# A change to a kernel

A Trainium2 kernel in raw Bass. Each change is traced through the code before it is run; then its result is given, and at the end why.

## The kernel

This version passes the check below. Parts that the changes do not touch are left out, as marked.

~~~python
from contextlib import ExitStack
import numpy as np
import concourse.bass as bass
from concourse import mybir
F32 = mybir.dt.float32
U8 = mybir.dt.uint8
ACT = mybir.ActivationFunctionType
ALU = mybir.AluOpType
AX = mybir.AxisListType
T, B, D = 112, 16, 256
N = T * B
S2, CD = 375, 192
# ... lines 13 to 23 left out
class Signal:
    def __init__(self, sem, base=HEAD):
        self.sem, self.base = sem, base
    def at(self, n):
        return self.sem, self.base + n
    def advance(self, n):
        self.base += n
class Chain:
    def __init__(self, eng, signal):
        self.eng, self.counter, self.n, self.start = eng, signal, 0, 0
    def link(self, ins):
        ins.then_inc(self.counter.sem, 1)
        self.n += 1
        self.eng.wait_ge(*self.counter.at(self.start + self.n))
# ... lines 38 to 41 left out
        self.per, self.done = per, self.start + self.n
# ... lines 43 to 47 left out
    def close(self):
        self.counter.advance(self.start + self.n)
class Core:
    def __init__(self, nc, ctx):
        self.nc, self.signals, self.tiles = nc, {}, 0
        self.X = ctx.enter_context(nc.sbuf_tensor("X", [T, B * D], F32))
        self.XT = ctx.enter_context(nc.sbuf_tensor("XT", [KP, 2, N], F32))
        self.ident = ctx.enter_context(nc.sbuf_tensor("ident", [KP, KP], F32))
        self.ps = ctx.enter_context(nc.psum_tensor("ps", [KP, 8, 512], F32))
        self.spark, self.sparks = ctx.enter_context(nc.sbuf_tensor("spark", [1, 64], F32)), 0
        for name in SIGNALS:
            self.signals[name] = Signal(ctx.enter_context(nc.semaphore(name)))
        for name in FROM_ZERO:
            self.signals[name] = Signal(ctx.enter_context(nc.semaphore(name)), 0)
    def tile(self, ctx, name, shape, dtype=F32):
        self.tiles += 1
        return ctx.enter_context(self.nc.sbuf_tensor(f"{name}_{self.tiles}", shape, dtype))
    def __getitem__(self, name):
        return self.signals[name]
    def advance(self, **events):
        for name, n in events.items():
            self.signals[name].advance(n)
# ... lines 70 to 72 left out
    def x(self, b):
        return self.X[:, bass.ds(b * D, D)]
SIGNALS = ["vec_step", "act_step", "pool_step",
           "pack_in", "const_in", "ctx_in0", "ctx_in1", "exp_in0", "exp_in1", "toep_in0", "toep_in1",
           "x_in", "x_out", "stats_done", "rstd_done", "norm_done", "norm_tr", "norm_ev",
# ... lines 78 to 85 stand in the diff
           "pv_mm", "ot_ev", "wo_mm", "res_done", "mask_done", "job_mm", "job_out", "ri_done",
# ... lines 87 to 93 stand in the diff
    def view(field, parts=None):
        off, p, cols = layout[field]
        return tile[0:(parts or p), off:off + cols]
# ... lines 97 to 99 left out
def layer_norm(k, pack=None, keep=None, rms_w=None, source=None, plain=True, ahead=None,
               meanwhile=None):
    nc = k.nc
    src = source if source is not None else k.X
    with ExitStack() as ctx:
        sb = lambda n, s: k.tile(ctx, n, s, F32)
# ... lines 106 to 111 left out
        xn = sb("ln_xn", [T, 4, D])
# ... lines 113 to 117 left out
        with nc.Block(no_gpsimd_drain=True) as block:
            @block.sync
            def _(sp):
                if pack is not None:
                    tile, dram, total = pack
                    h = total // 2
                    sp.dma_start(tile[:, 0:h], dram[:, 0:h]).then_inc(k["pack_in"].sem, 16)
                    sp.dma_start(tile[:, h:total], dram[:, h:total]).then_inc(k["pack_in"].sem, 16)
                    if ahead is not None:
                        ahead(sp)
                    sp.wait_ge(*k["pack_in"].at(32))
# ... lines 129 to 177 left out
            def _(g):
                for n in range(4 if two_pows else 2):
                    cols = slice(n % 2 * HB, (n % 2 + 1) * HB)
                    out = rstd if n < 2 else both
                    g.wait_ge(*stats.at(n + 1))
                    g.tensor_tensor(out[:, cols], tmp[:, cols], half[:, cols], ALU.pow).then_inc(rdone.sem, 1)
                if meanwhile is not None:
                    meanwhile(g)
            @block.tensor
            def _(pe):
                with pe.Fori(0, B // 4) as i:
                    for u in range(4):
                        pe.wait_ge(*ndone.at(4 * i + u + 1))
                        pe.wait_ge(*nev.at(4 * i + u - 3))
                        for c in range(2):
                            last = pe.transpose(k.ps[0:KP, u, c * T:(c + 1) * T], xn[:, u, c * KP:(c + 1) * KP],
                                                k.ident[0:T, 0:T])
                        last.then_inc(ntr.sem, 1)
# ... lines 196 to 212 left out
        k.advance(pack_in=32 if pack is not None else 0, stats_done=4 if two_pows else 2,
                  rstd_done=4 if two_pows else 2, norm_done=B, norm_tr=B, norm_ev=B)
def feed_forward(k, name, dram, layout, experts, rows, hidden, gated, act_fn, gates=None, src=None):
    nc = k.nc
    src = k.XT if src is None else src
    ring = min(hidden, 4)
# ... lines 219 to 221 left out
    pairs = max(experts // 2, 1)
# ... lines 223 to 326 left out
        k.advance(up_mm=n * hidden, up_act=n * hidden, up_used=n * hidden if gated else 0, down_mm=n,
                  down_added=n * GB, exp_in0=16 * ((experts + 1) // 2), exp_in1=16 * (experts // 2))
def router(k, E, w, bias, gates, mode):
    nc = k.nc
    with ExitStack() as ctx:
        sb = lambda n, s: k.tile(ctx, n, s, F32)
# ... lines 333 to 341 left out
        n_g = 1 if mode == "topk_sum" else E
        g3 = gates[:, :].rearrange("p (e b) -> p b e", b=B)
        with nc.Block(no_gpsimd_drain=True) as block:
# ... lines 345 to 375 left out
            def _(v):
# ... lines 377 to 404 left out
                else:
# ... lines 406 to 411 left out
                    else:
                        ch.link(v.tensor_tensor(ex[:, :, :], ex[:, :, :],
                                                inv[:, :].unsqueeze(2).broadcast_to([T, B, E]), ALU.mult))
# ... lines 415 to 457 stand in the diff
    gates = k.tile(ctx, name + "_gates", [T, spec["experts"] * B], F32)
    layer_norm(k, pack=(tile, dram, lay["_total"]))
    if spec["mode"] == "fixed":
        fixed_gates(k, gates, p("b2"))
    else:
        E = lay["router"][2] // 2
# ... lines 464 to 466 left out
    elay, edram = packs[name + "_experts"]
    feed_forward(k, name, edram, elay, spec["experts"], KP, spec["hidden"], spec["gated"], spec["act"], gates)
def fixed_gates(k, gates, b2):
    nc = k.nc
    logits = [0.0, 100.0, 0.0, 0.0]
    E = len(logits)
    with ExitStack() as ctx:
        sb = lambda n, s: k.tile(ctx, n, s, F32)
        ex = sb("fg_ex", [T, E])
        sm = sb("fg_sum", [T, 1])
        gT = sb("fg_gT", [E, T])
        br = sb("fg_b", [T, D])
        with nc.Block(no_gpsimd_drain=True) as block:
# ... lines 480 to 499 left out
            def _(act):
                act.wait_ge(*k["gate_v"].at(1))
                act.activation(ex[:, :], ex[:, :], ACT.Exp).then_inc(k["gate_a"].sem, 1)
                act.wait_ge(*k["gt_tr"].at(1))
                act.activation(gT[:, :], k.ps[0:E, 4, 0:T], ACT.Copy).then_inc(k["gt_ev"].sem, 1)
            @block.tensor
            def _(pe):
                pe.wait_ge(*k["gate_v"].at(2))
                pe.transpose(k.ps[0:E, 4, 0:T], ex[:, :], k.ident[0:T, 0:T]).then_inc(k["gt_tr"].sem, 1)
                pe.wait_ge(*k["gt_ev"].at(1))
                pe.matmul(k.ps[0:T, 6, 0:D], gT[:, :], b2, start=True, stop=True).then_inc(k["gb_mm"].sem, 1)
        k.advance(gate_v=2, gate_a=1, gt_tr=1, gt_ev=1, gb_mm=1)
# ... lines 512 to 517 left out
KT = 128
PICKS = 2
def token_tiles(E):
    return (PICKS * N + E * (KT - 1)) // KT
# ... lines 522 to 531 stand in the diff
    with ExitStack() as ctx:
        sb = lambda n, sh: k.tile(ctx, n, sh, F32)
        earlier, ones = sb("earlier", [T, T]), sb("ones", [T, T])
        chosen, slot, hit = sb("chosen", [T, E, B]), sb("slot_f", [T, E, B]), sb("hit", [T, E, B])
        total, sums = sb("total", [T, E, B]), sb("sums", [T, 2, E, B])
# ... lines 537 to 548 stand in the diff
                g.wait_ge(*s["rg_const"].at(1))
                g.affine_select(out=earlier[:, :], in_=ones[:, :], compare_op=ALU.is_gt, fill=0.0, base=0,
                                pattern=[[1, T]], channel_multiplier=-1).then_inc(s["rg_const"].sem, 1)
            @block.tensor
            def _(pe):
                pe.wait_ge(*s["rg_const"].at(2))
                pe.wait_ge(*s["rg_chosen"].at(1))
                pe.matmul(k.ps[0:T, 0, 0:E * B], earlier[:, :], flat(chosen), start=True, stop=True)
                pe.matmul(k.ps[0:T, 1, 0:E * B], ones[:, :], flat(chosen), start=True, stop=True).then_inc(
                    s["rg_counted"].sem, 1)
            @block.vector
            def _(v):
                ch = Chain(v, s["vec_step"])
                v.tensor_scalar(flat(chosen), gates[:, :], 0.0, None, ALU.is_gt).then_inc(s["rg_chosen"].sem, 1)
                v.wait_ge(*s["rg_chosen"].at(1))
# ... lines 564 to 593 left out
                ch.link(v.tensor_scalar(pick[:, 0, :], pick[:, 0, :], none, None, ALU.add))
                ch.link(v.scalar_tensor_tensor(hit[:, :, :], slot[:, :, :], 1.0, chosen[:, :, :], ALU.add,
                                               ALU.mult))
# ... lines 597 to 603 stand in the diff
                    ch.link(v.tensor_tensor(hit[:, :, :], hit[:, :, :], g3, ALU.mult))
# ... lines 605 to 629 stand in the diff
    first_cols = 2 * wide
    assert layout["w1"] == (0, KP, first_cols) and wide == 1024 and NT % 2 == 1
    rest = total - first_cols
    o2, ob = (layout[f][0] - first_cols for f in ("w2", "b1"))
    with ExitStack() as ctx:
        sb = lambda n, sh: k.tile(ctx, name + "_" + n, sh, F32)
        xs, xT = sb("xs", [KT, 2, D]), sb("xsT", [KP, 2, 2, KT])
# ... lines 637 to 642 left out
        x_in, y_out = [s["rg_in0"], s["rg_in1"]], [s["rg_out0"], s["rg_out1"]]
        def expert(eng, t):
            return nc.values_load(route.expert[0:1, bass.ds(t, 1)], engines=[eng], min_val=0,
# ... lines 646 to 689 stand in the diff
                    pe.wait_ge(*x_in[u].at(8 * (t - u) + 16))
                    pe.wait_ge(*s["rg_xT"].at(t - 1))
                    for c in range(2):
                        last = pe.transpose(k.ps[:, 4 + u, c * KT:(c + 1) * KT], xs[:, u, c * KP:(c + 1) * KP],
                                            k.ident[:, :])
                    last.then_inc(s["rg_turned"].sem, 1)
                def first_product(t, u):
                    pe.wait_ge(*s["rg_xT"].at(t + 1))
                    pe.wait_ge(*w_in[u].at(8 * (t - u) + 16))
                    pe.wait_ge(*s["rg_hT"].at(t - 1))
# ... lines 700 to 705 left out
                        last.then_inc(s["rg_up"].sem, 1)
# ... lines 707 to 714 left out
                    last.then_inc(s["rg_down"].sem, 1)
# ... lines 716 to 726 left out
            def _(act):
# ... lines 728 to 731 left out
                        s["rg_xT"].sem, 1)
                def step(t, u):
# ... lines 734 to 736 left out
                    if gated:
                        act.wait_ge(*s["rg_hT"].at(t))
                    else:
                        act.wait_ge(*s["rg_down"].at(t - 1))
                    for m in range(hidden):
                        if m == 4:
                            act.wait_ge(*s["rg_up"].at(2 * t + 2))
# ... lines 744 to 746 left out
                    last.then_inc(s["rg_first" if gated else "rg_hT"].sem, 1)
                copy_tokens(0, 0)
                in_turn(act, step)
            @block.vector
# ... lines 751 to 757 stand in the diff
                        copy_y(t - 1, 1 - u)
                    if gated:
                        e = expert(mybir.EngineType.DVE, t)
                        v.wait_ge(*s["rg_first"].at(t + 1))
                        v.wait_ge(*s["rg_up"].at(2 * t + 2))
                        v.wait_ge(*s["rg_down"].at(t - 1))
                        for m in range(hidden):
                            last = v.scalar_tensor_tensor(hT[:, u, m, :], k.ps[:, 2 * u + 1, m * KT:(m + 1) * KT],
                                                          weights[:, bass.ds(e * rest + (ob + 4 + m), 1)],
                                                          first[:, m, :], ALU.add, ALU.mult)
# ... lines 768 to 803 stand in the diff
    tile, p = pack_tile(k, ctx, name + "_pack", lay)
    elay, edram = packs[name + "_experts"]
    elay = dict(elay, _experts=E)
    first_cols, total = elay["w1"][2], elay["_total"]
    rest = total - first_cols
    weights = k.tile(ctx, name + "_weights", [KP, E * rest])
    gates = k.tile(ctx, name + "_gates", [T, E * B])
    xn = k.tile(ctx, name + "_xn", [T, B * D])
    route = Routing(k, ctx, E)
    def load_experts(sp):
        for e in range(E):
# ... lines 815 to 831 stand in the diff
    tile, p = pack_tile(k, ctx, name + "_pack", lay)
    pack = {f: p(f) for f in lay if f != "_total"}
    C = H * dh // KP
# ... lines 835 to 837 left out
    R = max(dh, 32)
    E = R // dh
# ... lines 840 to 842 left out
    TURNS = B // 2
# ... lines 844 to 847 left out
    sb = lambda n, sh, d=F32: k.tile(ctx, name + "_" + n, sh, d)
    src = sb("src", [KP, 2, 2, S2])
    KT = sb("kT", [KP, 2, C, S2])
# ... lines 851 to 871 left out
                         .broadcast_to([T, B * S2])).then_inc(s["x_in"].sem, 16)
    def constants(g):
        ch = Chain(g, s["pool_step"])
# ... lines 875 to 885 left out
    k.advance(pool_step=constants.links)
    if W == 4:
        places = {(0, "a"): ("K", 0), (0, "b"): ("K", 1), (1, "a"): ("O", 0), (1, "b"): ("Q", 0),
                  (2, "b"): ("V", 0), (3, "a"): ("V", 1), (3, "b"): ("V", 2)}
    else:
        places = {(0, "a"): ("K", 0), (0, "b"): ("K", 1), (1, "a"): ("K", 2), (1, "b"): ("K", 3),
                  (2, "a"): ("O", 0), (2, "b"): ("Q", 0), (3, "a"): ("V", 0), (3, "b"): ("V", 1),
                  (3, "c"): ("V", 2)}
    by_vector = ("K", "Q", "V", "O")
    TURN, OUT = 2, 3
    order = list(places.values())
# ... lines 897 to 910 left out
        if (p, at) not in places:
# ... lines 912 to 938 left out
        def _(sp):
            for b in (2, 3):
                sp.wait_ge(*job_mm.at(prepared(b - 2, J_V)))
                load_context(sp, b, b % 2)
            with sp.Fori(2, TURNS) as i:
                for u in range(2):
                    sp.wait_ge(*job_mm.at(prepared(i * 2 + u - 2, J_V)))
                    load_context(sp, i * 2 + u, u)
# ... lines 947 to 1190 left out
    k.advance(sc_mm=units, sc_read=units if clamp else 0, max_done=units * HALVES, exp_done=units, ri_done=units,
              prob_done=units, pt_mm=units * KN, pt_ev_a=units * KN, pv_mm=units // E, ot_ev=B, job_mm=B * JN, job_out=B * JN,
              x_in=16 if mask else 0, mask_done=B if mask else 0, ctx_in0=TURNS * 16, ctx_in1=TURNS * 16,
              pool_step=1 if "bo" in pack else 0)
def self_attention(k, ctx, name, packs):
    nc, s = k.nc, k.signals
    lay, dram = packs[name]
    tile, p = pack_tile(k, ctx, name + "_pack", lay)
    wq, wk, wv, wo = (chunks(p(n), 2) for n in ("wq", "wk", "wv", "wo"))
    sb = lambda n, sh: k.tile(ctx, name + "_" + n, sh, F32)
    UH, U, TURNS = 8, 4, B // 2
    TURN, OUT = 2, 3
    xs = sb("xs", [KP, 2, 2, T])
    KT = sb("kT", [KP, 2, 2, T])
# ... lines 1205 to 1213 left out
        ch = Chain(g, s["pool_step"])
# ... lines 1215 to 1221 left out
    k.advance(pool_step=3)
# ... lines 1223 to 1394 left out
    k.advance(sc_mm=units, max_done=units, exp_done=units, ri_done=units, prob_done=units, pt_mm=2 * units,
              pt_ev_a=2 * units, pv_mm=B, ot_ev=B, job_mm=3 * B, job_out=3 * B, xs_copied=B, pool_step=1)
# ... lines 1397 to 1416 left out
        f.update(qs=parity_scale(dh))
# ... lines 1418 to 1426 left out
    f.update(bq=columns(w["bq"]), bk=columns(w["bk"]), bv=on_rows(w["bv"]), bo=on_rows(w["bo"]),
             hm=columns(np.repeat(w["head_mask"], 16)), qs=parity_scale(16))
    return {name: packed(f)}
def sub_l3_xattn(k, ctx, name, packs):
    nc = k.nc
    lay, dram = packs[name]
# ... lines 1433 to 1436 left out
    sb = lambda n, sh: k.tile(ctx, name + "_" + n, sh, F32)
# ... lines 1438 to 1443 left out
    k.advance(pool_step=1)
    qT = sb("qT", [KP, 2, 2, T])
    KT = sb("kT", [KP, 2, 2, S2])
# ... lines 1447 to 1451 left out
    TURNS = B // 2
    with nc.Block(no_gpsimd_drain=True) as block:
        @block.sync
        def _(sp):
            with sp.Fori(0, TURNS) as i:
                for u in range(2):
                    sp.wait_ge(*s["v_mm"].at((i * 2 + u - 1) * KN))
                    sp.dma_start(src[0:CR, u, :, :], k.aps["in_ctx"][bass.ds(i * 2 + u, 1), :, :, :]
                                 .rearrange("b p c n -> (b p) c n")).then_inc(ctx_in[u].sem, 16)
# ... lines 1461 to 1565 left out
    k.advance(lin_mm=B, qm_done=B, kt_mm=2 * B, kt_ev=2 * B, v_mm=B * KN, v_ev=B * KN, sc_mm=B, max_done=B,
              exp_done=B, pt_mm=B, pt_ev_a=B, pv_mm=B, res_done=B, ctx_in0=TURNS * 16, ctx_in1=TURNS * 16)
# ... lines 1568 to 1581 left out
        sb = lambda n, sh: k.tile(ctx, "po_" + n, sh, F32)
# ... lines 1583 to 1640 left out
        k.advance(norm_done=B, norm_tr=B, norm_ev=B, wo_mm=B, res_done=B)
def sub_l0_attn(k, ctx, name, packs):
    nc = k.nc
    lay, dram = packs[name]
# ... lines 1645 to 1647 left out
    outer = lambda n, sh: k.tile(ctx, name + "_" + n, sh, F32)
    V = outer("V", [T, B * D])
    GV = outer("G", [T, B * D])
    R, K, E = (outer(n, [KP, N]) for n in ("R", "K", "E"))
    with ExitStack() as mid:
        sb = lambda n, sh: k.tile(mid, name + "_" + n, sh, F32)
# ... lines 1654 to 1815 left out
                def store(n, dst, rows, cols, fn, **kw):
                    act.wait_ge(*prod.at(n + 1))
                    act.activation(dst, k.ps[rows, bank(n), 0:cols], fn, **kw).then_inc(done.sem, 1)
# ... lines 1819 to 1838 left out
        k.advance(p_a=10 * G, p_b=10 * G, p_c=first_job(G), p_d=first_job(G), p_e=2, p_f=2, p_g=2 * G - 2)
    O = V
    rwkv_matrix(k, name, p, R, K, E, V, O)
    with ExitStack() as mid:
        sb = lambda n, sh: k.tile(mid, name + "_" + n, sh, F32)
# ... lines 1844 to 1869 left out
            def _(act):
                act.wait_ge(*s["p_a"].at(1))
                act.activation(sq[:, :], O[:, :], ACT.Square).then_inc(s["p_b"].sem, 1)
                act.activation(GV[:, :], GV[:, :], ACT.Silu).then_inc(s["p_b"].sem, 1)
            @block.gpsimd
            def _(g):
                g.wait_ge(*s["p_a"].at(2))
                g.tensor_tensor(rstd[:, :], var[:, :], half[:, :], ALU.pow).then_inc(s["p_c"].sem, 1)
        k.advance(p_a=2, p_b=2, p_c=1)
# ... lines 1879 to 1884 left out
        sb = lambda n, sh: k.tile(ctx, name + "_" + n, sh, F32)
# ... lines 1886 to 2084 left out
                def store(g, b):
                    n = g * GB + b
                    act.wait_ge(*outs.at(n + 1))
                    act.activation(O[:, n * D:(n + 1) * D], k.ps[0:T, 6 + b % 2, 0:D], ACT.Copy).then_inc(copied.sem, 1)
# ... lines 2089 to 2169 left out
        k.advance(rw_zero=3, rw_rb=1, **{"rw_" + n: G for n in ("sums", "exps", "q", "masked", "k", "kk", "p", "diag",
                                                                "diag_ev", "tr", "ad")},
                  **{"rw_" + n: B for n in ("tm", "lev", "taken", "whole", "out", "copied")})
# ... lines 2173 to 2178 left out
    for rows in (64, 96):
# ... lines 2180 to 2201 left out
        def _(pe):
            with pe.Fori(0, G) as g:
                for c in range(C):
                    pe.wait_ge(*s["lin_act"].at(g * C + c - C + 1))
                    for kc in range(2):
                        last = pe.matmul(k.ps[:, c, 0:GT], w[:, kc, c * KP:(c + 1) * KP],
                                         k.XT[:, kc, bass.ds(g * GT, GT)], start=(kc == 0), stop=(kc == 1))
                    last.then_inc(s["lin_mm"].sem, 1)
        if meanwhile is not None:
            @block.vector
            def _(v):
                meanwhile(v)
        @block.scalar
        def _(act):
            k.table(act, fn)
            with act.Fori(0, G) as g:
                for c in range(C):
                    act.wait_ge(*s["lin_mm"].at(g * C + c + 1))
                    act.activation(dst[:, c, bass.ds(g * GT, GT)], k.ps[:, c, 0:GT], fn,
                                   bias=bias[:, c:c + 1] if bias is not None else 0.0).then_inc(
                                       s["lin_act"].sem, 1)
    k.advance(lin_mm=G * C, lin_act=G * C)
def backwards(ap):
    step, n = ap.ap[-1]
    return bass.AP(tensor=ap.tensor, offset=ap.offset + (n - 1) * step, ap=[*ap.ap[:-1], [-step, n]])
TQ = 64
# ... lines 2228 to 2230 left out
    lay, dram = packs[name]
    tile, p = pack_tile(k, ctx, name + "_pack", lay)
    outer = lambda n, sh: k.tile(ctx, name + "_" + n, sh, F32)
# ... lines 2234 to 2238 left out
        sb = lambda n, sh: k.tile(mid, name + "_" + n, sh, F32)
# ... lines 2240 to 2248 left out
            ib = lambda n, sh: k.tile(inner, name + "_" + n, sh, F32)
# ... lines 2250 to 2260 left out
                def _(sp):
                    sp.wait_ge(*rows_ready.at(2))
                    sp.dma_start(rows_dram[T:2 * T - 1, :], zero[0:T - 1, :]).then_inc(rows_out.sem, 16)
                    sp.dma_start(rows_dram[0:T, :], hT[:, :]).then_inc(rows_out.sem, 16)
                    sp.wait_ge(*rows_out.at(32))
                    load_toeplitz(sp, 0)
                    load_toeplitz(sp, 1)
# ... lines 2268 to 2368 left out
            ib = lambda n, sh: k.tile(inner, name + "_" + n, sh, F32)
# ... lines 2370 to 2375 left out
                def _(sp):
                    for q in range(2, NQ):
                        sp.wait_ge(*prod.at((q - 1) * per))
                        load_toeplitz(sp, q)
# ... lines 2380 to 2418 left out
                    v.memset(xq[:, :, :, :], 0.0).then_inc(s["vec_step"].sem, 1)
# ... lines 2420 to 2441 left out
    k.advance(pool_step=1)
# ... lines 2443 to 2457 left out
    lay, dram = packs[name]
    tile, p = pack_tile(k, ctx, name + "_pack", lay)
    sb = lambda n, sh: k.tile(ctx, name + "_" + n, sh, F32)
# ... lines 2461 to 2465 left out
    xs = sb("xs", [KP, 2, 2, T])
# ... lines 2467 to 2476 left out
        ch = Chain(v, s["vec_step"])
# ... lines 2478 to 2598 left out
def build_program(nc, aps, layouts, layers):
    with ExitStack() as ctx:
# ... lines 2601 to 2603 left out
        with nc.Block(no_gpsimd_drain=True) as block:
            names = list(SIGNALS)
            @block.gpsimd
            def _(g):
                g.memset(k.spark[:, :], 0.0)
            def raise_all(eng, part):
                for name in names[part::4]:
                    eng.sem_inc(k[name].sem, HEAD)
            @block.vector
            def _(v):
                raise_all(v, 0)
            @block.scalar
            def _(act):
                raise_all(act, 1)
            @block.tensor
            def _(pe):
                raise_all(pe, 2)
# ... lines 2621 to 2629 stand in the diff
            def _(v):
                v.memset(routed_zeros[:, :], 0.0).then_inc(k["vec_step"].sem, 1)
                v.wait_ge(*k["vec_step"].at(1))
# ... lines 2633 to 2641 stand in the diff
                             aps["in_x"].rearrange("b t d -> t b d")).then_inc(k["x_in"].sem, 16)
                sp.wait_ge(*k["x_in"].at(16))
            @block.gpsimd
            def _(g):
                g.memset(k.ident[:, :], 0.0).then_inc(k["pool_step"].sem, 1)
                g.wait_ge(*k["pool_step"].at(1))
                g.affine_select(out=k.ident[:, :], in_=k.ident[:, :], compare_op=ALU.not_equal, fill=1.0, base=0,
                                pattern=[[-1, KP]], channel_multiplier=1).then_inc(k["pool_step"].sem, 1)
                g.wait_ge(*k["pool_step"].at(2))
# ... lines 2651 to 2661 left out
        with nc.Block(no_gpsimd_drain=True) as block:
            @block.sync
            def _(sp):
# ... lines 2665 to 2671 stand in the diff
    return v.reshape(-1, rows).T
def on_rows(v, parts=KP):
    return np.broadcast_to(v.reshape(1, -1), (parts, v.size))
# ... lines 2675 to 2683 left out
def host_ffn(name, a):
    w = {key[len(name) + 1:]: v for key, v in a.items() if key.startswith(name + "_")}
    if name == "L0_ffn":
        small = dict(router=by_rows(w["router_w"]), b2=w["b2"][None])
        experts = [dict(w1=by_rows(w["w1"]), w2=by_rows(w["w2"]), b1=columns(w["b1"]))]
    elif name == "L1_ffn":
        small = dict(router=by_rows(w["Wr"]), router_b=w["br"][:, None], b2=w["b2"])
        experts = [dict(w1=by_rows(w["W1"][e]), w2=by_rows(w["W2"][e]), b1=columns(w["b1"][e])) for e in range(8)]
    elif name == "L2_ffn":
        small = dict(router=by_rows(w["w_gate"].T), b2=w["b2"])
        experts = [dict(w1=by_rows(w["W1"][e]), w2=by_rows(w["W2"][e]), b1=columns(w["b1"][e])) for e in range(8)]
    else:
        small = dict(b2=w["b2"][:4])
# ... lines 2697 to 2702 stand in the diff
def lay_out(inputs, layers):
    a = {n: np.asarray(v) for n, v in inputs.items()}
# ... lines 2705 to 2732 left out
~~~

## The check

Each version is built for the chip and then run in the instruction-level simulator with its race detector on. The run must end, and the outputs must be finite and agree with the reference within bounds. A version can fail by a data race, a semaphore race, a deadlock, NaN or inf, wrong values, a read of memory that it has not written, or a refusal by the build. The simulator fills memory that was never written with NaN and refuses most reads of bytes that still belong to an earlier tile.

## Change 1, to the kernel above

~~~diff
--- before.py
+++ after.py
@@ -78,16 +78,16 @@
            "up_mm", "up_act", "up_used", "down_mm", "down_added",
            "lin_mm", "lin_act", "lin_vec",
            "rt_mm", "rt_ev", "rt_tr", "rt_lg", "gate_v", "gate_a", "gs_copied", "gt_tr", "gt_ev", "gb_mm", "gb_added",
-           "rows_zeroed", "rg_const", "rg_chosen", "rg_counted", "rg_placed", "rg_in0", "rg_in1", "rg_out0",
-           "rg_out1", "rg_turned", "rg_xT", "rg_up", "rg_w0", "rg_w1", "rg_first", "rg_hT", "rg_down", "rg_y",
-           "rg_added",
+           "rows_zeroed", "rg_const", "rg_chosen", "rg_counted", "rg_hot", "rg_listed", "rg_put",
+           "rg_turned", "rg_xT", "rg_up", "rg_w0", "rg_w1", "rg_first", "rg_hT", "rg_down", "rg_y", "rg_got0", "rg_got1", "rg_got2",
+           "rg_got3",           "rg_added",
            "v_padded", "ones_row", "kt_mm", "kt_ev", "v_mm", "v_ev", "qm_done", "ctx_used", "xs_copied",
            "sc_mm", "sc_read", "max_done", "exp_done", "prob_done", "pt_mm", "pt_ev_a",
            "pv_mm", "ot_ev", "wo_mm", "res_done", "mask_done", "job_mm", "job_out", "ri_done",
            "rw_sums", "rw_exps", "rw_q", "rw_masked", "rw_k", "rw_kk", "rw_p", "rw_diag", "rw_diag_ev", "rw_tr",
            "rw_ad", "rw_tm", "rw_lev", "rw_taken", "rw_whole", "rw_out", "rw_copied", "rw_zero", "rw_rb",
            "p_a", "p_b", "p_c", "p_d", "p_e", "p_f", "p_g", "p_h", "p_i", "p_j", "p_k", "p_l"]
-FROM_ZERO = ["rg_put", "rg_got0", "rg_got1", "rg_got2", "rg_got3"]
+FROM_ZERO = ["rg_in0", "rg_in1", "rg_out0", "rg_out1"]
 def pack_tile(k, ctx, name, layout):
     total = layout["_total"]
     tile = k.tile(ctx, name, [KP, total], F32)
@@ -415,43 +415,108 @@
                         ch.link(v.tensor_reduce(gates[:, :], ex[:, :, :], AX.X, ALU.add))
                 ch.close()
         k.advance(rt_mm=G, rt_ev=G, rt_tr=G, rt_lg=G, gate_v=1, gate_a=1)
-def add_second_biases(k, gates, n_g, b2, meanwhile=None):
+def add_second_biases(k, gates, n_g, b2, route=None, consts=None):
     g3 = gates[:, :].rearrange("p (e b) -> p b e", b=B)
+    s = k.signals
     with ExitStack() as ctx:
         gs = k.tile(ctx, "gates_in_order", [T, B, n_g], F32)
         gT = k.tile(ctx, "gates_turned", [n_g, B, T], F32)
+        if route is not None:
+            picks, part = PICKS * B, PICKS * B // 4
+            most = route.tiles + 2
+            sb = lambda n, sh: k.tile(ctx, n, sh, F32)
+            past, rest, place = sb("past", [T, picks, most]), sb("rest", [T, picks]), sb("place", [T, picks, KT])
+            owned = sb("owned", [T, picks, 2, most - 1])
+            chosen = route.pick[:, :, :].rearrange("p n b -> p (n b)")
+            spare = k.tile(ctx, "spare", [KT, most - 1], F32)
+            marks, ranks, ids, spares = consts
+            along = lambda ap, n: ap.unsqueeze(2).broadcast_to([T, ap.shape[1], n])
         with k.nc.Block(no_gpsimd_drain=True) as block:
-            if meanwhile is not None:
-                block.gpsimd(meanwhile)
             @block.tensor
             def _(pe):
-                pe.wait_ge(*k["gs_copied"].at(1))
+                def biases(i):
+                    b = 2 * i
+                    pe.wait_ge(*s["gt_ev"].at(b // 4 + 1))
+                    pe.wait_ge(*s["gb_added"].at(i - 1))
+                    for j in range(2):
+                        last = pe.matmul(k.ps[0:T, 4 + i % 2, j * D:(j + 1) * D], gT[:, b + j, :], b2, start=True,
+                                         stop=True)
+                    last.then_inc(s["gb_mm"].sem, 1)
+                def list_rows(c):
+                    pe.wait_ge(*s["rg_hot"].at(c + 1))
+                    for n in range(c * part, (c + 1) * part):
+                        last = pe.matmul(k.ps[0:KT, 6, 0:2 * (most - 1)], place[:, n, :],
+                                         owned[:, n, :, :].rearrange("p w q -> p (w q)"), start=(n == 0),
+                                         stop=(n == picks - 1))
+                    last.then_inc(s["rg_listed"].sem, 1)
+                pe.wait_ge(*s["gs_copied"].at(1))
                 for q in range(B // 4):
                     for j in range(4):
                         last = pe.transpose(k.ps[0:n_g, q, j * T:(j + 1) * T], gs[:, 4 * q + j, :],
                                             k.ident[0:T, 0:T])
-                    last.then_inc(k["gt_tr"].sem, 1)
-                for b in range(0, B, 2):
-                    pe.wait_ge(*k["gt_ev"].at(b // 4 + 1))
-                    pe.wait_ge(*k["gb_added"].at(b // 2 - 1))
-                    for j in range(2):
-                        last = pe.matmul(k.ps[0:T, 4 + b // 2 % 2, j * D:(j + 1) * D], gT[:, b + j, :], b2,
-                                         start=True, stop=True)
-                    last.then_inc(k["gb_mm"].sem, 1)
+                    last.then_inc(s["gt_tr"].sem, 1)
+                for i in range(4):
+                    biases(i)
+                for c in range(4):
+                    if route is not None:
+                        list_rows(c)
+                    if c < 2:
+                        biases(4 + 2 * c)
+                        biases(5 + 2 * c)
             @block.scalar
             def _(act):
                 for q in range(B // 4):
-                    act.wait_ge(*k["gt_tr"].at(q + 1))
+                    act.wait_ge(*s["gt_tr"].at(q + 1))
                     act.activation(gT[:, 4 * q:4 * q + 4, :], chunks(k.ps[0:n_g, q, 0:4 * T], 4),
-                                   ACT.Copy).then_inc(k["gt_ev"].sem, 1)
+                                   ACT.Copy).then_inc(s["gt_ev"].sem, 1)
             @block.vector
             def _(v):
-                v.tensor_copy(gs[:, :, :], g3).then_inc(k["gs_copied"].sem, 1)
-                for b in range(0, B, 2):
-                    v.wait_ge(*k["gb_mm"].at(b // 2 + 1))
-                    v.tensor_tensor(k.X[:, b * D:(b + 2) * D], k.ps[0:T, 4 + b // 2 % 2, 0:2 * D],
-                                    k.X[:, b * D:(b + 2) * D], ALU.add).then_inc(k["gb_added"].sem, 1)
-        k.advance(gs_copied=1, gt_tr=B // 4, gt_ev=B // 4, gb_mm=B // 2, gb_added=B // 2)
+                ch = Chain(v, s["vec_step"])
+                def add(i):
+                    b = 2 * i
+                    v.wait_ge(*s["gb_mm"].at(i + 1))
+                    v.tensor_tensor(k.X[:, b * D:(b + 2) * D], k.ps[0:T, 4 + i % 2, 0:2 * D],
+                                    k.X[:, b * D:(b + 2) * D], ALU.add).then_inc(s["gb_added"].sem, 1)
+                def own_tiles():
+                    ch.link(v.tensor_tensor(past[:, :, :], along(chosen, most),
+                                            marks.unsqueeze(1).broadcast_to([T, picks, most]), ALU.is_ge))
+                    ch.link(v.tensor_reduce(rest[:, :], past[:, :, :], AX.X, ALU.add))
+                    ch.link(v.tensor_scalar(rest[:, :], rest[:, :], -float(KT), float(KT), ALU.mult, ALU.add))
+                    ch.link(v.tensor_tensor(rest[:, :], rest[:, :], chosen, ALU.add))
+                    ch.link(v.tensor_tensor(past[:, :, 0:most - 1], past[:, :, 0:most - 1], past[:, :, 1:most],
+                                            ALU.subtract))
+                def own_rows():
+                    for w in range(2):
+                        last = v.tensor_tensor(owned[:, :, w, :], past[:, :, 0:most - 1],
+                                               along(ids[:, w * picks:(w + 1) * picks], most - 1), ALU.mult)
+                    ch.link(last)
+                def places(c):
+                    at = slice(c * part, (c + 1) * part)
+                    v.tensor_tensor(place[:, at, :], along(rest[:, at], KT),
+                                    ranks.unsqueeze(1).broadcast_to([T, part, KT]), ALU.is_equal).then_inc(
+                                        s["rg_hot"].sem, 1)
+                v.tensor_copy(gs[:, :, :], g3).then_inc(s["gs_copied"].sem, 1)
+                if route is None:
+                    for i in range(B // 2):
+                        add(i)
+                else:
+                    own_tiles()
+                    add(0)
+                    add(1)
+                    own_rows()
+                    for c in range(4):
+                        places(c)
+                        if c < 3:
+                            add(2 + 2 * c)
+                            add(3 + 2 * c)
+                    v.wait_ge(*s["rg_listed"].at(4))
+                    listed = k.ps[0:KT, 6, 0:2 * (most - 1)].rearrange("p (w q) -> p w q", w=2)
+                    ch.link(v.scalar_tensor_tensor(spare[:, :], listed[:, 1, :], 0.0, spares, ALU.is_equal, ALU.mult))
+                    v.tensor_copy(route.rows[:, 0, :], listed[:, 0, :])
+                    v.tensor_tensor(route.rows[:, 1, :], listed[:, 1, :], spare[:, :], ALU.add)
+                ch.close()
+        k.advance(gs_copied=1, gt_tr=B // 4, gt_ev=B // 4, gb_mm=B // 2, gb_added=B // 2,
+                  rg_hot=4 if route is not None else 0, rg_listed=4 if route is not None else 0)
 def sub_ffn(k, ctx, name, packs, spec):
     lay, dram = packs[name]
     tile, p = pack_tile(k, ctx, name + "_pack", lay)
@@ -522,10 +587,11 @@
 class Routing:
     def __init__(self, k, ctx, E):
         self.tiles = token_tiles(E)
-        self.slot = k.tile(ctx, "slot", [T, PICKS, B], mybir.dt.int32)
+        self.pick = k.tile(ctx, "pick", [T, PICKS, B], F32)
+        self.rows = k.tile(ctx, "rows", [KT, 2, self.tiles + 1], mybir.dt.int32)
         self.weight = k.tile(ctx, "weight", [T, PICKS, B], F32)
         self.expert = k.tile(ctx, "expert", [1, self.tiles + 2], mybir.dt.int32)
-def place_tokens(k, route, gates, E, steps, turns):
+def place_tokens(k, route, xn, gates, E, steps, turns):
     nc, s = k.nc, k.signals
     most = N // KT
     none = float((route.tiles + 1) * KT)
@@ -537,12 +603,17 @@
         over, used = sb("over", [T, E, most]), sb("used", [T, E])
         ends, start = sb("ends", [T, 2, E]), sb("start", [T, E])
         passed, owner = sb("passed", [1, route.tiles + 2, E]), sb("owner", [1, route.tiles + 2])
-        pick = sb("pick", [T, PICKS, B])
+        pick = route.pick
         two = sb("two", [T, B])
         flat = lambda ap: ap[:, :, :].rearrange("p e b -> p (e b)")
         by_token = lambda ap: ap[:, :, :].rearrange("p e b -> p b e")
         g3 = gates[:, :].rearrange("p (e b) -> p e b", e=E)
         with nc.Block(no_gpsimd_drain=True) as block:
+            @block.sync
+            def _(sp):
+                sp.wait_ge(*s["rows_zeroed"].at(32))
+                sp.dma_start(k.rows_x[1:1 + N, :].rearrange("(b t) d -> t b d", t=T),
+                             xn[:, :].rearrange("t (b d) -> t b d", b=B)).then_inc(s["rg_put"].sem, 16)
             @block.gpsimd
             def _(g):
                 g.memset(ones[:, :], 1.0).then_inc(s["rg_const"].sem, 1)
@@ -597,7 +668,6 @@
                 ch.link(v.tensor_reduce(pick[:, 1, :], by_token(hit), AX.X, ALU.max))
                 ch.link(v.tensor_scalar(pick[:, 1, :], pick[:, 1, :], 1.0, None, ALU.subtract))
                 ch.link(v.tensor_tensor(pick[:, 1, :], pick[:, 1, :], pick[:, 0, :], ALU.max))
-                v.tensor_copy(route.slot[:, :, :], pick[:, :, :]).then_inc(s["rg_placed"].sem, 1)
                 for n in range(PICKS):
                     ch.link(v.tensor_tensor(hit[:, :, :], slot[:, :, :],
                                             pick[:, n:n + 1, :].broadcast_to([T, E, B]), ALU.is_equal))
@@ -605,25 +675,16 @@
                     ch.link(v.tensor_reduce(route.weight[:, n, :], by_token(hit), AX.X, ALU.add))
                 ch.link(v.tensor_tensor(two[:, :], pick[:, 1, :], pick[:, 0, :], ALU.is_gt))
                 v.tensor_tensor(route.weight[:, 1, :], route.weight[:, 1, :], two[:, :], ALU.mult)
+                ch.link(v.tensor_scalar(two[:, :], two[:, :], -none, none, ALU.mult, ALU.add))
+                ch.link(v.tensor_tensor(pick[:, 1, :], pick[:, 1, :], two[:, :], ALU.add))
                 ch.link(v.tensor_tensor(passed[:, :, :], turns[:, :, :],
                                         ends[0:1, ea:ea + 1, :].broadcast_to([1, route.tiles + 2, E]), ALU.is_ge))
                 ch.link(v.tensor_reduce(owner[:, :], passed[:, :, :], AX.X, ALU.add))
                 ch.link(v.tensor_scalar(owner[:, :], owner[:, :], float(E - 1), None, ALU.min))
                 v.tensor_copy(route.expert[:, :], owner[:, :])
                 ch.close()
-        k.advance(rg_const=2, rg_chosen=1, rg_counted=1, rg_placed=1)
-def scatter_tokens(k, route, xn, rows):
-    s = k.signals
-    def scatter(g):
-        g.wait_ge(*s["rows_zeroed"].at(16))
-        for b in range(B):
-            for n in range(PICKS):
-                g.indirect_dma_start(rows[:, :],
-                                     bass.IndirectOffsetOnAxis(ap=route.slot[:, n, b:b + 1], axis=0),
-                                     xn[:, b * D:(b + 1) * D], None).then_inc(s["rg_put"].sem, 16)
-        g.wait_ge(*s["rg_put"].at(16 * PICKS * B))
-    return scatter
-def expert_tiles(k, route, name, weights, dram, layout, rows_in, rows_out, hidden, gated, act_fn):
+        k.advance(rg_const=2, rg_chosen=1, rg_counted=1)
+def expert_tiles(k, route, name, weights, dram, layout, hidden, gated, act_fn):
     nc, s = k.nc, k.signals
     NT, total = route.tiles, layout["_total"]
     wide = (2 if gated else 1) * hidden * KP
@@ -646,44 +707,53 @@
                                   max_val=layout["_experts"] - 1,
                                   skip_runtime_bounds_check_because="place_tokens clamps it to the experts")
         def in_turn(eng, step):
-            step(0, 0)
-            with eng.Fori(0, NT // 2) as i:
+            for t in range(3):
+                step(t, t % 2)
+            with eng.Fori(1, NT // 2) as i:
                 for u in range(2):
                     step(2 * i + u + 1, 1 - u)
         with nc.Block(no_gpsimd_drain=True) as block:
             @block.sync
             def _(sp):
-                def load(t, u):
-                    sp.dma_start(xs[:, u, :], rows_in[bass.ds(t * KT, KT), :]).then_inc(x_in[u].sem, 16)
                 def load_first(t, u):
                     e = expert(mybir.EngineType.SP, t)
                     sp.wait_ge(*s["rg_up"].at(2 * t - 2))
                     sp.dma_start(w1[:, u, :, :].rearrange("p c n -> p (c n)"),
                                  dram[bass.ds(e, 1), :, 0:first_cols].rearrange("e p n -> (e p) n")).then_inc(
                                      w_in[u].sem, 16)
-                def store(t, u):
-                    sp.wait_ge(*s["rg_y"].at(t + 1))
-                    sp.dma_start(rows_out[bass.ds(t * KT, KT), :], y[:, u, :]).then_inc(y_out[u].sem, 16)
                 for t in range(2):
-                    load(t, t)
                     load_first(t, t)
-                sp.wait_ge(*s["rg_turned"].at(1))
-                load(2, 0)
                 load_first(2, 0)
                 with sp.Fori(0, NT // 2) as i:
                     for u in range(2):
-                        t = 2 * i + u + 1
-                        sp.wait_ge(*s["rg_turned"].at(t + 1))
-                        load(t + 2, 1 - u)
-                        load_first(t + 2, 1 - u)
-                        store(t - 1, u)
-                store(NT - 1, 0)
-                sp.wait_ge(*x_in[0].at(16 * ((NT + 3) // 2)))
-                sp.wait_ge(*x_in[1].at(16 * ((NT + 2) // 2)))
+                        load_first(2 * i + u + 3, 1 - u)
                 sp.wait_ge(*w_in[0].at(16 * ((NT + 3) // 2)))
                 sp.wait_ge(*w_in[1].at(16 * ((NT + 2) // 2)))
-                sp.wait_ge(*y_out[0].at(16 * ((NT + 1) // 2)))
-                sp.wait_ge(*y_out[1].at(16 * (NT // 2)))
+            @block.gpsimd
+            def _(g):
+                def fetch(t):
+                    g.wait_ge(*s["rg_turned"].at(t - 1))
+                    g.indirect_dma_start(xs[:, t % 2, :], None, k.rows_x[:, :],
+                                         bass.IndirectOffsetOnAxis(ap=route.rows[:, 0, t:t + 1], axis=0)).then_inc(
+                                             x_in[t % 2].sem, 16)
+                def send(t):
+                    g.wait_ge(*s["rg_y"].at(t + 1))
+                    g.indirect_dma_start(k.rows_y[:, :],
+                                         bass.IndirectOffsetOnAxis(ap=route.rows[:, 1, t:t + 1], axis=0),
+                                         y[:, t % 2, :], None).then_inc(y_out[t % 2].sem, 16)
+                g.wait_ge(*s["rg_put"].at(16))
+                fetch(0)
+                fetch(1)
+                for t in range(NT):
+                    if t + 2 <= NT:
+                        fetch(t + 2)
+                    if t > 0:
+                        send(t - 1)
+                send(NT - 1)
+                g.wait_ge(*x_in[0].at(16 * ((NT + 2) // 2)))
+                g.wait_ge(*x_in[1].at(16 * ((NT + 1) // 2)))
+                g.wait_ge(*y_out[0].at(16 * ((NT + 1) // 2)))
+                g.wait_ge(*y_out[1].at(16 * (NT // 2)))
             @block.tensor
             def _(pe):
                 def turn_tokens(t, u):
@@ -751,7 +821,8 @@
             def _(v):
                 def copy_y(t, u):
                     v.wait_ge(*s["rg_down"].at(t + 1))
-                    v.wait_ge(*y_out[u].at(8 * (t - u)))
+                    if not (isinstance(t, int) and t < 2):
+                        v.wait_ge(*y_out[u].at(8 * (t - u)))
                     v.tensor_copy(y[:, u, :], k.ps[:, 6 + u, 0:D]).then_inc(s["rg_y"].sem, 1)
                 def step(t, u):
                     if not (isinstance(t, int) and t == 0):
@@ -768,36 +839,44 @@
                         last.then_inc(s["rg_hT"].sem, 1)
                 in_turn(v, step)
                 copy_y(NT - 1, 0)
-        k.advance(rg_in0=16 * ((NT + 3) // 2), rg_in1=16 * ((NT + 2) // 2), rg_out0=16 * ((NT + 1) // 2),
+        k.advance(rg_put=16, rg_in0=16 * ((NT + 2) // 2), rg_in1=16 * ((NT + 1) // 2), rg_out0=16 * ((NT + 1) // 2),
                   rg_out1=16 * (NT // 2), rg_turned=NT + 1, rg_xT=NT + 1, rg_up=2 * NT, rg_w0=16 * ((NT + 3) // 2),
                   rg_w1=16 * ((NT + 2) // 2), rg_hT=NT, rg_first=NT if gated else 0, rg_down=NT, rg_y=NT)
-def gather_results(k, route, name, rows):
+def gather_results(k, route, name):
     s = k.signals
-    ring = 4
+    parts = 8
+    per = B // parts
     with ExitStack() as ctx:
-        got = k.tile(ctx, name + "_got", [T, ring, PICKS * D], F32)
-        into = [s[f"rg_got{r}"] for r in range(ring)]
+        got = k.tile(ctx, name + "_got", [T, B, PICKS, D], F32)
+        into = [s[f"rg_got{r}"] for r in range(4)]
         with k.nc.Block(no_gpsimd_drain=True) as block:
-            @block.gpsimd
-            def _(g):
-                for b in range(B):
-                    if b >= ring:
-                        g.wait_ge(*s["rg_added"].at(b - ring + 1))
-                    for n in range(PICKS):
-                        g.indirect_dma_start(got[:, b % ring, n * D:(n + 1) * D], None, rows[:, :],
-                                             bass.IndirectOffsetOnAxis(ap=route.slot[:, n, b:b + 1], axis=0)
-                                             ).then_inc(into[b % ring].sem, 16)
+            def load(eng, r):
+                rows = k.rows_y[1:1 + PICKS * N, :].rearrange("(b n t) d -> t b n d", n=PICKS, t=T)
+                for q in range(r, parts, 2):
+                    if q >= 4:
+                        eng.wait_ge(*into[q % 4].at(16))
+                    eng.dma_start(got[:, q * per:(q + 1) * per, :, :], rows[:, q * per:(q + 1) * per, :, :]).then_inc(
+                        into[q % 4].sem, 16)
+                for q in range(r, 4, 2):
+                    eng.wait_ge(*into[q].at(32))
+            @block.sync
+            def _(sp):
+                load(sp, 0)
+            @block.scalar
+            def _(act):
+                load(act, 1)
             @block.vector
             def _(v):
                 ch = Chain(v, s["vec_step"])
                 for b in range(B):
-                    v.wait_ge(*into[b % ring].at(16 * PICKS * (b // ring + 1)))
-                    ch.link(v.scalar_tensor_tensor(k.x(b), got[:, b % ring, 0:D], route.weight[:, 0, b:b + 1],
-                                                   k.x(b), ALU.mult, ALU.add))
-                    v.scalar_tensor_tensor(k.x(b), got[:, b % ring, D:2 * D], route.weight[:, 1, b:b + 1],
-                                           k.x(b), ALU.mult, ALU.add).then_inc(s["rg_added"].sem, 1)
+                    q = b // per
+                    v.wait_ge(*into[q % 4].at(16 * (q // 4 + 1)))
+                    ch.link(v.scalar_tensor_tensor(k.x(b), got[:, b, 0, :], route.weight[:, 0, b:b + 1], k.x(b),
+                                                   ALU.mult, ALU.add))
+                    v.scalar_tensor_tensor(k.x(b), got[:, b, 1, :], route.weight[:, 1, b:b + 1], k.x(b), ALU.mult,
+                                           ALU.add).then_inc(s["rg_added"].sem, 1)
                 ch.close()
-        k.advance(rg_added=B, **{f"rg_got{r}": 16 * PICKS * (B // ring) for r in range(ring)})
+        k.advance(rg_added=B, **{f"rg_got{r}": 32 for r in range(4)})
 def sub_routed_ffn(k, ctx, name, packs, spec):
     E = spec["experts"]
     lay, dram = packs[name]
@@ -815,17 +894,16 @@
             sp.dma_start(weights[:, e * rest:(e + 1) * rest], edram[e, :, first_cols:total]).then_inc(k["exp_in0"].sem, 16)
     layer_norm(k, pack=(tile, dram, lay["_total"]), keep=xn, ahead=load_experts)
     router(k, E, chunks(p("router"), 2), p("router_b") if "router_b" in lay else None, gates, spec["mode"])
-    place_tokens(k, route, gates, E, p("steps").rearrange("p (e j) -> p e j", e=E),
+    place_tokens(k, route, xn, gates, E, p("steps").rearrange("p (e j) -> p e j", e=E),
                  p("turns").rearrange("p (t e) -> p t e", e=E))
-    add_second_biases(k, gates, E, p("b2"), meanwhile=scatter_tokens(k, route, xn, k.rows_in))
-    k.advance(rg_put=16 * PICKS * B)
+    add_second_biases(k, gates, E, p("b2"), route, (p("marks")[0:T, :], p("ranks")[0:T, :], p("ids"), p("spares")))
     with k.nc.Block(no_gpsimd_drain=True) as block:
         @block.tensor
         def _(pe):
             pe.wait_ge(*k["exp_in0"].at(16 * E))
     k.advance(exp_in0=16 * E)
-    expert_tiles(k, route, name, weights, edram, elay, k.rows_in, k.rows_out, spec["hidden"], spec["gated"], spec["act"])
-    gather_results(k, route, name, k.rows_out)
+    expert_tiles(k, route, name, weights, edram, elay, spec["hidden"], spec["gated"], spec["act"])
+    gather_results(k, route, name)
 def context_attention(k, ctx, name, packs, H, dh, mask=False, clamp=False):
     nc = k.nc
     lay, dram = packs[name]
@@ -2621,9 +2699,9 @@
             @block.sync
             def _(sp):
                 raise_all(sp, 3)
-        tiles = token_tiles(8) + 2
-        k.rows_in = nc.dram_tensor("rows_in", [tiles * KT, D], F32).ap()
-        k.rows_out = nc.dram_tensor("rows_out", [(tiles - 2) * KT, D], F32).ap()
+        blank = PICKS * N // KT + 1
+        k.rows_x = nc.dram_tensor("rows_x", [1 + N, D], F32).ap()
+        k.rows_y = nc.dram_tensor("rows_y", [1 + PICKS * N + (token_tiles(8) + 1) * KT, D], F32).ap()
         routed_zeros = k.tile(ctx, "zeros", [KT, D])
         with nc.Block(no_gpsimd_drain=True) as block:
             @block.vector
@@ -2633,9 +2711,10 @@
             @block.scalar
             def _(act):
                 act.wait_ge(*k["vec_step"].at(1))
-                act.dma_start(k.rows_in.rearrange("(n p) d -> p n d", p=KT),
-                              routed_zeros[:, :].unsqueeze(1).broadcast_to([KT, tiles, D])).then_inc(
+                act.dma_start(k.rows_y[0:blank * KT, :].rearrange("(n p) d -> p n d", p=KT),
+                              routed_zeros[:, :].unsqueeze(1).broadcast_to([KT, blank, D])).then_inc(
                                   k["rows_zeroed"].sem, 16)
+                act.dma_start(k.rows_x[0:1, :], routed_zeros[0:1, :]).then_inc(k["rows_zeroed"].sem, 16)
             @block.sync
             def _(sp):
                 sp.dma_start(k.X[:, :].rearrange("t (b d) -> t b d", b=B),
@@ -2665,7 +2744,7 @@
                 sp.dma_start(aps["out"].rearrange("b t d -> t b d"),
                              k.X[:, :].rearrange("t (b d) -> t b d", b=B)).then_inc(k["x_out"].sem, 16)
                 sp.wait_ge(*k["x_out"].at(16))
-                sp.wait_ge(*k["rows_zeroed"].at(16))
+                sp.wait_ge(*k["rows_zeroed"].at(32))
 def by_rows(w, rows=KP):
     return w.reshape(-1, rows, w.shape[1]).transpose(1, 0, 2).reshape(rows, -1)
 def columns(v, rows=KP):
@@ -2697,6 +2776,14 @@
         experts = [dict(w1=by_rows(w["W1"][e]), w2=by_rows(w["W2"][e]), b1=columns(w["b1"][e])) for e in range(4)]
     if FFN[name]["experts"] == 8:
         small["steps"] = on_rows(np.tile(np.arange(N // KT, dtype=np.float32) * KT, 8))
+        at = np.arange(T, dtype=np.float32)[:, None]
+        pairs = np.arange(PICKS * B, dtype=np.float32)[None]
+        pick, batch = pairs // B, pairs % B
+        small["ids"] = np.concatenate([1 + batch * T + at, 1 + (batch * PICKS + pick) * T + at], axis=1)
+        small["marks"] = on_rows(np.arange(token_tiles(8) + 2, dtype=np.float32) * KT)
+        small["spares"] = (1 + PICKS * N + np.arange(token_tiles(8) + 1, dtype=np.float32)[None] * KT
+                           + np.arange(KT, dtype=np.float32)[:, None])
+        small["ranks"] = on_rows(np.arange(KT, dtype=np.float32))
         small["turns"] = on_rows(np.repeat(np.arange(token_tiles(8) + 2, dtype=np.float32), 8), 1)
     done = [packed(e) for e in experts]
     return {name: packed(small), name + "_experts": (np.stack([d[0] for d in done]), done[0][1])}
~~~

### Trace

1. Hunks in order.
 - Names: `rg_hot`, `rg_listed` are new, `rg_placed` goes; `rg_put`, `rg_got0..3` move to the raised `SIGNALS`, `rg_in0/1`, `rg_out0/1` to `FROM_ZERO`.
 - `add_second_biases`: new tiles `past`, `rest`, `place`, `owned`, `spare`; PSUM bank 6; reordered bias matmuls in banks 4 and 5.
 - `Routing`: `pick` and `rows` replace `slot`.
 - `place_tokens`: SP copies `xn` to `rows_x`; `two` and `pick[:, 1]` are rewritten; the scatter goes.
 - `expert_tiles`: indirect fetch and send on GpSimd, three peeled steps, `copy_y` guard, new advances.
 - `gather_results`: plain DMAs from SP and ACT into `got`.
 - Setup: `rows_x`, `rows_y` and two zero fills. Host: `ids`, `marks`, `spares`, `ranks`.

2. Does a semaphore keep the wrong base? The Trainium skill's DMA page asks for a dedicated semaphore that is 0 at first use. The GpSimd DMAs now use `rg_in*` and `rg_out*`, all at base 0; `rg_put` and `rg_got*` are now incremented by SP and ACT, as `x_in` is on a raised base. In `copy_y`, `at(8*(t-u))` for t=0,1 would be 0 and is skipped. No printed wait goes below zero on a zero-based name.

3. Sizes. NT = (3584+1016)//128 = 35; `most` = 37; `owned` has 36 columns, `rows` has 36. `marks` has 37, `spares` 36, `ids` 64, `ranks` 128. `marks` and `ranks` are cut to 112 rows; `ids` is built with 112 rows; `spares` has 128. All match their operands.

4. Arithmetic, with slot 300: `past` is one for marks 0,128,256, sum 3; `rest` = -384+128+300 = 44. The difference with `past[:, :, 1:most]` leaves one only in column 2. `owned` carries the two ids there, and `place` is one at rank 44, so the matmul puts the ids at row 44, column 2. The in-place shifted subtract reads j and j+1 and writes j; ascending order never reads a written element. A missing second pick becomes pick+4608, which passes all 37 marks, so its owned row is zero.

5. Index targets. First id: 1+batch*112+t, at most 1792, inside `rows_x` of 1793 rows and equal to the row the `(b t) d` copy writes. Second id: 1+(2*batch+pick)*112+t, matching the gather's `(b n t)`. Empty ranks fetch row 0, zeroed by ACT, and send to 3585+128t+p, at most 8192, inside 8193 rows. The skill warns that scatter indices must be unique within one DMA; distinct p and distinct ids give that.

6. PE against DVE in `add_second_biases`. PE: biases 0..3, list 0, biases 4,5, list 1, biases 6,7, lists 2,3. DVE: add 0,1, places 0, add 2,3, places 1, add 4,5, places 2, add 6,7, places 3. `biases(2)` needs add 0; list 0 needs places 0, after add 1, whose matmul is already issued. `biases(4)` needs `gb_added` 3, from add 2, whose matmul precedes list 0. List 1 needs places 1, after add 3; add 4 needs `gb_mm` 5, issued before list 1. `biases(6)` needs add 4, which follows places 1. No cycle exists.

7. Bank 6 accumulation: 32 matmuls write 72 columns, `start` only at n=0. The interleaved `start=True` matmuls go to banks 4 and 5. The PSUM page says a first matmul clears only its own 2 KiB bank, so the partial list stays. DVE reads bank 6 after `rg_listed.at(4)`; each of its three instructions takes one PSUM input, and all write SBUF.

8. Is `owned[:, :, 0, :]` visible to PE? Only w=1 is linked, and `places(0)` raises `rg_hot` after that wait. DVE is strict FIFO by the skill, and `rg_hT` is raised likewise on the last of several DVE writes. The `rows` writes finish the block and are read two blocks later; the final `route.expert` copy is likewise read in a later block.

9. The tail of `place_tokens`: the `route.weight[:, 1, :]` multiply reads `two` with no link, and the next instruction now rewrites `two`. Is this write after read unordered? Both run on DVE. The VectorE page's measured danger is stale reads after writes, not a later write overtaking an earlier read. The read precedes the write in one FIFO. The detector's treatment of this pair is the only residue. The following `pick` add waits for the linked `two`, and its producer `max` was linked.

10. Fetch counts: fetch 0,1, then t+2 for t=0..33, giving tiles 0..35, 18 on each semaphore, 288. The final waits are 16*(37//2)=288 and 16*(36//2)=288, equal to the advances. PE turns 36 tiles; tile 35 waits 8*34+16=288 on `x_in[1]`. `fetch(2)` waits for `rg_turned` 1, so slot 0 has been read and its earlier DMA has landed; no two DMAs share one semaphore in flight.

11. Sends: `send(t)` waits `rg_y` t+1. Step 3 calls `copy_y(2,0)`, waiting `y_out[0]` 16, from send 0. Step 34 calls `copy_y(33,1)`, waiting 256 = sends 1..31 odd. The last `copy_y(34,0)` waits 272 = 17 sends, tiles 0..32. Totals 288 and 272 match the advances. The loop runs i=1..16, tiles 3..34, after peeled 0,1,2.

12. Could GpSimd stall everything at `send(t-1)`? Before it, fetch t+2 was issued. `copy_y(t-1)` needs `rg_down` t and send t-3, issued two trips earlier. PE needs at most the next tile, already requested. The exact order of PE's step is in left-out lines, but two tiles of lead are present.

13. SP weights: loads 0,1,2, then 2i+u+3 for i=0..16, ending at 36: 19 even, 18 odd, matching 304 and 288. Tile 36 waits `rg_up` 70 = 2*35. `expert` has 37 entries.

14. DRAM order. SP waits `rows_zeroed` 32, both fills, before the put; the later blocks that send into `rows_y` follow this one. GpSimd waits `rg_put` 16 before fetch 0. Fills cover rows 0..3711, so every gathered row 1..3584 is defined; a stale row of the former layer meets weight 0. `rows_x` is rewritten only after the fetches are awaited.

15. Gather: SP loads parts 0,2,4,6 and ACT 1,3,5,7; part q+4 waits for 16 from part q. DVE waits 16 or 32. Each semaphore ends at 32, the advance. `got` is 32 KiB per partition and `place` 16 KiB. X, XT and `xn` take 46 KiB and the `weights` tile of the eight 1024-wide experts at most about 66 KiB, so nothing printed nears 208 KiB.

16. Forecast: every count, index and handshake agrees. The riskiest access is the scatter to `rows_y` by computed ids, closed by the unique `spares` and the zero fill; the unlinked reader of `two` is the remaining doubt. A pass is expected.

Verdict before the run: it passes the check (chance of passing: 80 in 100).

### Result

The version passed the check. It also gave the right result on a Trainium2 chip.

## Why change 1 passed

A near version failed with a data race:

~~~text
RaceCondition: Single-core race (core 0)
WRITE(rows_y) without proper synchronization with prior op WRITE(rows_y) that updates rg_out0 to 16, but this WRITE only waited on rg_out0 >= 0. Both are SDMA packets (numbered per (queue, engine) ring, over the whole run, in the order their producers registered them): prior is packets on SWDGE queue 0 (qPoolDynamic) engines 0,1,2,3,4,5,6,7,8,9,10,11,12,13,14,15 (#4 on engine 0); current is packets on SWDGE queue 0 (qPoolDynamic) engines 0,1,2,3,4,5,6,7,8,9,10,11,12,13,14,15 (#6 on engine 0): the two DMAs spray these bytes over their engines differently (or the simulator does not know which en [cut]
[cut]
~~~

From that version to this one (the hunks that bear on the fault; 5 others are left out):

~~~diff
--- before.py
+++ after.py
@@ -429,5 +429,6 @@
             owned = sb("owned", [T, picks, 2, most - 1])
             chosen = route.pick[:, :, :].rearrange("p n b -> p (n b)")
-            marks, ranks, ids = consts
+            spare = k.tile(ctx, "spare", [KT, most - 1], F32)
+            marks, ranks, ids, spares = consts
             along = lambda ap, n: ap.unsqueeze(2).broadcast_to([T, ap.shape[1], n])
         with k.nc.Block(no_gpsimd_drain=True) as block:
@@ -510,5 +511,8 @@
                             add(3 + 2 * c)
                     v.wait_ge(*s["rg_listed"].at(4))
-                    v.tensor_copy(route.rows[:, :, :].rearrange("p w q -> p (w q)"), k.ps[0:KT, 6, 0:2 * (most - 1)])
+                    listed = k.ps[0:KT, 6, 0:2 * (most - 1)].rearrange("p (w q) -> p w q", w=2)
+                    ch.link(v.scalar_tensor_tensor(spare[:, :], listed[:, 1, :], 0.0, spares, ALU.is_equal, ALU.mult))
+                    v.tensor_copy(route.rows[:, 0, :], listed[:, 0, :])
+                    v.tensor_tensor(route.rows[:, 1, :], listed[:, 1, :], spare[:, :], ALU.add)
                 ch.close()
         k.advance(gs_copied=1, gt_tr=B // 4, gt_ev=B // 4, gb_mm=B // 2, gb_added=B // 2,
@@ -892,5 +897,5 @@
     place_tokens(k, route, xn, gates, E, p("steps").rearrange("p (e j) -> p e j", e=E),
                  p("turns").rearrange("p (t e) -> p t e", e=E))
-    add_second_biases(k, gates, E, p("b2"), route, (p("marks")[0:T, :], p("ranks")[0:T, :], p("ids")))
+    add_second_biases(k, gates, E, p("b2"), route, (p("marks")[0:T, :], p("ranks")[0:T, :], p("ids"), p("spares")))
     with k.nc.Block(no_gpsimd_drain=True) as block:
         @block.tensor
@@ -2697,5 +2702,5 @@
         blank = PICKS * N // KT + 1
         k.rows_x = nc.dram_tensor("rows_x", [1 + N, D], F32).ap()
-        k.rows_y = nc.dram_tensor("rows_y", [blank * KT, D], F32).ap()
+        k.rows_y = nc.dram_tensor("rows_y", [1 + PICKS * N + (token_tiles(8) + 1) * KT, D], F32).ap()
         routed_zeros = k.tile(ctx, "zeros", [KT, D])
         with nc.Block(no_gpsimd_drain=True) as block:
@@ -2707,5 +2712,5 @@
             def _(act):
                 act.wait_ge(*k["vec_step"].at(1))
-                act.dma_start(k.rows_y.rearrange("(n p) d -> p n d", p=KT),
+                act.dma_start(k.rows_y[0:blank * KT, :].rearrange("(n p) d -> p n d", p=KT),
                               routed_zeros[:, :].unsqueeze(1).broadcast_to([KT, blank, D])).then_inc(
                                   k["rows_zeroed"].sem, 16)
@@ -2777,4 +2782,6 @@
         small["ids"] = np.concatenate([1 + batch * T + at, 1 + (batch * PICKS + pick) * T + at], axis=1)
         small["marks"] = on_rows(np.arange(token_tiles(8) + 2, dtype=np.float32) * KT)
+        small["spares"] = (1 + PICKS * N + np.arange(token_tiles(8) + 1, dtype=np.float32)[None] * KT
+                           + np.arange(KT, dtype=np.float32)[:, None])
         small["ranks"] = on_rows(np.arange(KT, dtype=np.float32))
         small["turns"] = on_rows(np.repeat(np.arange(token_tiles(8) + 2, dtype=np.float32), 8), 1)
~~~

The scatter in `send(t)` was the easiest place to break. Consecutive sends use different semaphores, and nothing makes `send(1)` wait for `send(0)` to land. They are safe only if their rows of `rows_y` are disjoint. Real picks have distinct ids from `small["ids"]`. Ranks with no pick come out of the listing matmul as 0, and `spare` turns that 0 into 3585+128t+p, a row of its own for each tile t and partition p. The largest is 8192, and `rows_y` has 8193 rows.

The near version copied the listing straight into `route.rows`, so every empty rank wrote row 0. Its message reports two `rows_y` writes from the Pool queue: the earlier raises `rg_out0` to 16, and the later waited only on `rg_out0 >= 0`. The pair is likely `send(0)` and `send(1)`, since `send(1)` has no wait behind the first DMA's completion. The lines that differ and bear on this are the `spares` table, the `is_equal`/`mult` instruction with the add, and the longer `rows_y`.

The deciding rule is the DMA page's: two DMAs on one queue that write the same bytes are not ordered by the queue; a wait on the first's completion semaphore orders them. The message applies it. The printed gather starts at row 1, so row 0 is never read there; whether the near version would give wrong output on a chip is not run.

The trace in hindsight. The forecast was right. Step 5 decided it: it recounted the spare targets as 3585+128t+p up to 8192 within 8193 rows. It argued uniqueness within one DMA; the near run shows that disjointness between DMAs mattered too, and the same formula gives it, as step 16's reliance on the unique `spares` implies. The pass settles for the checker the doubt in step 9 about rewriting `two` after an unlinked reader. Step 12 rested on left-out PE lines, and step 15 took the expert weight size from lines not printed.

To carry over. When a scatter sends unused lanes to a dummy row, check that these rows differ both within one indirect DMA and between every two DMAs that no completion wait orders, even if no one reads the dummy row.
